# A change to a kernel

A Trainium2 kernel in raw Bass. Each change is traced through the code before it is run; then its result is given, and at the end why.

## The inputs

From the reference program:

~~~python
kernel_name = 'mk_cond_seq_d4_seqx_r4_c81b8e'
~~~

The reference program's inputs, by name, type and shape:

~~~text
x: float32 [4, 512, 288]
cond_1152: float32 [4, 288]
L0_cond_w_adaln: float32 [288, 1728]
L0_cond_b_adaln: float32 [1728]
L0_cond_w_qkv: float32 [288, 864]
L0_cond_b_qkv: float32 [864]
L0_cond_w_proj: float32 [288, 288]
L0_cond_b_proj: float32 [288]
L0_cond_w_gate: float32 [288, 4]
L0_cond_w1: float32 [4, 288, 1152]
L0_cond_b1: float32 [4, 1152]
L0_cond_w2: float32 [4, 1152, 288]
L0_cond_b2: float32 [4, 288]
L1_cond_P: float32 [288, 64]
L1_cond_W: float32 [2016, 288]
L1_cond_b: float32 [2016]
L2_cond_w_mod: float32 [288, 1728]
L2_cond_b_mod: float32 [1728]
L2_cond_w_qkv: float32 [288, 864]
L2_cond_b_qkv: float32 [864]
L2_cond_g_q: float32 [18]
L2_cond_g_k: float32 [18]
L2_cond_w_proj: float32 [288, 288]
L2_cond_b_proj: float32 [288]
L2_cond_w1: float32 [288, 1152]
L2_cond_b1: float32 [1152]
L2_cond_w2: float32 [1152, 288]
L2_cond_b2: float32 [288]
L3_cond_W_qkv: float32 [288, 864]
L3_cond_b_qkv: float32 [864]
L3_cond_W_proj: float32 [288, 288]
L3_cond_b_proj: float32 [288]
L3_cond_W_fc1: float32 [288, 1152]
L3_cond_b_fc1: float32 [1152]
L3_cond_W_fc2: float32 [1152, 288]
L3_cond_b_fc2: float32 [288]
L3_cond_W_ada: float32 [288, 1728]
L3_cond_b_ada: float32 [1728]
~~~

## The kernel

This version passes the check below. Parts that the changes do not touch are left out, as marked.

~~~python
from contextlib import ExitStack
import numpy as np
import concourse.bass as bass
from concourse import mybir
F32 = mybir.dt.float32
BF16 = mybir.dt.bfloat16
ALU = mybir.AluOpType
ACT = mybir.ActivationFunctionType
AX_X = mybir.AxisListType.X
P = 128
B, N, C = 4, 512, 288
TB = N // P
NT = B * TB
CH = 96
NC3 = C // CH
NH, HD = 16, C // 16
G = 4
NG = NH // G
GW = G * HD
HP = 32
# ... lines 21 to 25 left out
KM = 6 * HD
KS = KM + 3
SCALE = float(HD) ** -0.5
# ... lines 29 to 34 stand in the diff
A_KP = A_V + 2 * TB * G * HP * 4
# ... lines 36 to 43 stand in the diff
M_HID = 0
M_W1 = MH * N * 4
# ... lines 46 to 51 left out
class Signal:
    def __init__(self, sem, per):
        self.sem, self.per = sem, per
    def at(self, turn, k):
        return turn * self.per + (k + CREDIT)
def host_constants():
    r = np.arange(D)
    eye = np.eye(P, dtype=np.float32)
# ... lines 60 to 65 stand in the diff
        m = ((r[:, None] // (2 * b) == r[None] // (2 * b)) & (r[:, None] // b < r[None] // b))
        up.append(m)
# ... lines 68 to 72 left out
    sign = np.where(r[None] > r[:, None], 1.0, -1.0).astype(np.float32)
    halves = np.broadcast_to(2.0 ** -np.arange(SQUARINGS), (D, SQUARINGS)).astype(np.float32)
    over_k = np.broadcast_to(1.0 / np.arange(TAYLOR, 0, -1), (D, TAYLOR)).astype(np.float32)
    e = np.arange(E)
# ... lines 77 to 83 stand in the diff
        def sb(name, shape, dt=F32):
            return ctx.enter_context(nc.sbuf_tensor(name, shape, dt))
        def sem(name):
            return ctx.enter_context(nc.semaphore(name))
        signals = {"pe": [], "act": [], "dve": [], "pool": []}
        def signal(owner, name, per):
            s = Signal(sem(name), per)
            signals[owner].append(s)
            return s
        def grant_credit(eng, owner):
            for s in signals[owner]:
                eng.sem_inc(s.sem, CREDIT)
# ... lines 96 to 99 left out
        g_qk = sb("g_qk", [P, 2 * C])
        gates = sb("gates", [P, B, 2, C])
        xhat = sb("xhat", [P, TB, C])
        hT = sb("hT", [CH, NC3, N])
        h2T = sb("h2T", [CH, NC3, B * N])
        tmp = sb("tmp", [P, 2, C])
# ... lines 106 to 111 stand in the diff
        silu = sb("silu", [CH, NC3, B])
        silu_t = sb("silu_t", [CH, NC3, B])
        mod_bias = sb("mod_bias", [CH, 3, 4 * NC3])
# ... lines 115 to 117 left out
        var_eps = sb("var_eps", [P, 2, TB])
        rstd = sb("rstd", [P, TB])
        consts = sb("consts", [P, 2 * TB])
        half = sb("half", [D, 1])
        mx = sb("mx", [P, TB * G])
# ... lines 123 to 130 stand in the diff
        w_a = sb("w_a", [P, W_BYTES // 4])
        arena = sb("arena", [P, A_END // 4])
        assert I_BS + D * D * 4 <= A_END and M_W1 + 6 * C * NC3 * 4 + 2 * C * 4 <= M_LIN
        def at(base, n, dt=F32, p=P):
            a = arena[0:p, base // 4:base // 4 + (n * (2 if dt == BF16 else 4) + 3) // 4]
            return a.bitcast(BF16) if dt == BF16 else a
        qkv = at(A_QKV, TB * 3 * C).rearrange("p (t c) -> p t c", t=TB)
        vg = [at(A_V + i * TB * G * HP * 4, TB * G * HP).rearrange("p (t c) -> p t c", t=TB) for i in range(2)]
        kp = [at(A_KP + i * TB * G * 224, TB * G * 112, BF16).rearrange("p (h c) -> p h c", c=112) for i in range(2)]
        qp = [at(A_QP + i * TB * G * 224, TB * G * 112, BF16).rearrange("p (h c) -> p h c", c=112) for i in range(2)]
        SPL = TB * GW * 8
# ... lines 142 to 149 stand in the diff
        rD = at(A_RD, N)
        hid = at(M_HID, MH * N).rearrange("p (m n) -> p m n", m=MH)
# ... lines 152 to 170 left out
        small = lin(16 * D + C + SQUARINGS + TAYLOR)
# ... lines 172 to 204 left out
        psS = ctx.enter_context(nc.psum_tensor("psS", [P, 4, 512], F32))
        psM = ctx.enter_context(nc.psum_tensor("psM", [P, 2, 512], F32))
        psO = ctx.enter_context(nc.psum_tensor("psO", [P, 512], F32))
# ... lines 208 to 214 stand in the diff
        s_x = sem("x_loaded")
        s_attw = [sem(f"attention_weights_loaded_{l}") for l in range(3)]
# ... lines 217 to 224 left out
        s_init = sem("constant_tiles_set")
# ... lines 226 to 234 left out
        s_top_in = sem("top2_exp_asked")
        s_modstep = sem("mod_steps")
# ... lines 237 to 242 stand in the diff
        ln_stats = signal("dve", "ln_stats", TB)
        ln_mv = signal("dve", "ln_meanvar", TB)
        ln_eps = signal("pool", "ln_var_eps", 1)
        ln_rstd = signal("pool", "ln_rstd", 1)
# ... lines 247 to 262 stand in the diff
        max_mm = signal("pe", "max_scores", 16 * NG)
        max_done = signal("dve", "max_taken", 16 * NG)
        mparts = signal("dve", "max_split_steps", 3 * NG)
        m_ready = signal("dve", "max_parts_ready", NG)
        s_mm = signal("pe", "scores_ready", 8 * NG)
# ... lines 268 to 275 stand in the diff
        x1_ready = signal("dve", "x_after_attention", TB)
        gate_mm = signal("pe", "gate_product", 1)
# ... lines 278 to 301 left out
        rt_mm = signal("pe", "rotation_product", TB)
        rt_add = signal("dve", "rotation_added", TB)
# ... lines 304 to 309 stand in the diff
            def load_attention(l):
                n = LAYERS[l]
                sp.dma_start(w_qkv[:, :, :], dram[n + "_w_qkv"].rearrange("(c p) n -> p c n", p=CH)).then_inc(s_attw[l], 16)
                sp.dma_start(w_proj[:, :, :], dram[n + "_w_proj"]).then_inc(s_attw[l], 16)
                sp.dma_start(b_qkv[:, :], dram[n + "_b_qkv"].partition_broadcast(P)).then_inc(s_attw[l], 16)
            def load_mod(l):
                n = LAYERS[l]
                sp.dma_start(w_mod, dram[n + "_w_mod"].rearrange("(c p) n -> p c n", p=CH)).then_inc(s_modw[l], 16)
                for i, k in ((0, 2), (1, 5)):
                    sp.dma_start(gate_bias[:, i, :], dram[n + "_b_mod"][k * C:(k + 1) * C].partition_broadcast(P)).then_inc(s_modw[l], 16)
            def load_expert(l, e):
                n, q = LAYERS[l], WSET[l] + e
                w1, w2, b2, b1 = experts[e % 2]
                sp.dma_start(w1, dram[n + "_w1"][e].rearrange("(c p) n -> p c n", p=CH)).then_inc(s_mlpw[q], 16)
                sp.dma_start(w2, dram[n + "_w2"][e].rearrange("(m p) n -> p m n", p=P)).then_inc(s_mlpw[q], 16)
                sp.dma_start(b2, dram[n + "_b2"][e].partition_broadcast(P)).then_inc(s_mlpw[q], 16)
                sp.dma_start(b1, dram[n + "_b1"][e]).then_inc(s_mlpw[q], 16)
            sp.dma_start(cond[:, :, :], dram["cond"]).then_inc(s_start, 16)
            sp.dma_start(mod_bias[:, :, :], dram["mod_bias"]).then_inc(s_start, 16)
# ... lines 329 to 334 stand in the diff
            sp.dma_start(b_skew, dram["b_skew"].partition_broadcast(B)).then_inc(s_skew_b, 16)
            for i in range(8):
                if i >= 2:
                    sp.wait_ge(s_skew_mm, i - 1)
                sp.dma_start(w_skew[i % 2], dram["w_skew"][:, i * 512:(i + 1) * 512].rearrange("(c p) n -> p c n", p=CH)).then_inc(s_skew_w[i % 2], 16)
            load_expert(0, 0)
            sp.dma_start(w_gate[:, :, :], dram["w_gate"].rearrange("(c p) n -> p c n", p=CH)).then_inc(s_start, 16)
            sp.dma_start(g_qk[:, 0:C], dram["g_q"].partition_broadcast(P)).then_inc(s_start, 16)
            sp.dma_start(g_qk[:, C:2 * C], dram["g_k"].partition_broadcast(P)).then_inc(s_start, 16)
# ... lines 344 to 349 left out
            sp.dma_start(small, dram["c_small"]).then_inc(s_lin, 16)
# ... lines 351 to 370 left out
            for b in range(B):
                sp.wait_ge(x2_ready.sem, x2_ready.at(21 + b, 0))
                sp.dma_start(dram["out"][b].rearrange("(t p) c -> p t c", p=P), x[:, TB * b:TB * (b + 1), :]).then_inc(s_out, 16)
            sp.wait_ge(s_out, 16 * B)
        @block.gpsimd
        def _(pool):
            grant_credit(pool, "pool")
            def settle():
                pool.sem_inc(s_passed_pool, 1)
# ... lines 380 to 387 stand in the diff
                pool.wait_ge(ln_eps.sem, ln_eps.at(m, 1))
                pool.wait_ge(ln_xhat.sem, ln_xhat.at(m, 0))
                nc.gpsimd.tensor_tensor(rstd[:, :], var_eps[:, 0, :], consts[:, 0:TB], ALU.pow).then_inc(ln_rstd.sem, 1)
            def spread_silu(l):
# ... lines 392 to 430 stand in the diff
                pool.wait_ge(s_mod, 9 * (l + 1))
                if l == 0:
                    pool.wait_ge(s_skew_v, 8)
                for i in range(2):
                    v = vg[i].rearrange("p t (h c) -> p (t h) c", c=HP)
                    nc.gpsimd.memset(v[:, :, HD:HD + 1], 1.0)
                    nc.gpsimd.memset(v[:, :, HD + 1:HP], 0.0)
                    nc.gpsimd.memset(kp[i][:, :, KM:KS], 1.0).then_inc(s_init, 1)
# ... lines 439 to 445 stand in the diff
                pool.wait_ge(hh_mm.sem, hh_mm.at(j, 0))
                settle()
                nc.gpsimd.tensor_copy(pick[:, :], eye[0:D, bass.ds(j, 1)].to_broadcast([D, P])).then_inc(hh_pick.sem, 1)
                pool.wait_ge(hh_nrm2.sem, hh_nrm2.at(j, 1))
                nc.gpsimd.tensor_tensor(hs[:, 2:3], hs[:, 1:2], half[:, :], ALU.pow).then_inc(hh_nrm.sem, 1)
# ... lines 451 to 457 left out
        def _(act):
            grant_credit(act, "act")
            def modulate(m, b, kind):
                for c in range(NC3):
                    act.wait_ge(ln_T.sem, ln_T.at(m, c + 1))
                    nc.scalar.activation(hT[:, c, :], banks3[c][0:CH, :], ACT.Identity,
                                         bias=modT[:, kind, c, bass.ds(b, 1)],
# ... lines 465 to 487 stand in the diff
                                    act.wait_ge(av_done.sem, av_done.at(n, 4 * g + kb - 1))
                                act.wait_ge(s_mm.sem, s_mm.at(n, 8 * g + 2 * kb + h + 1))
# ... lines 490 to 499 stand in the diff
                with act.Fori(0, B) as b:
# ... lines 501 to 529 left out
        def _(dve):
            grant_credit(dve, "dve")
            v = nc.vector
            def settle():
                dve.sem_inc(s_passed_dve, 1)
            def layer_norm(m, b):
# ... lines 536 to 543 left out
                for t in range(TB):
                    v.tensor_scalar(xhat[:, t, :], x[:, b * TB + t, :], meanvar[:, t, 0:1], rstd[:, t:t + 1],
                                    ALU.subtract, ALU.mult).then_inc(ln_xhat.sem, 1)
            def qk_norm(b):
                heads = qkv[:, :, 0:2 * C].rearrange("p t (h c) -> p t h c", c=HD)
                sq = square.rearrange("p t (h c) -> p t h c", c=HD)
                def step(ins, k):
                    ins.then_inc(qkn.sem, 1)
                    dve.wait_ge(qkn.sem, qkn.at(b, k))
                def wide(a):
                    return a.unsqueeze(3).to_broadcast([P, TB, 2 * NH, HD])
# ... lines 555 to 558 left out
                last.then_inc(qkn.sem, 1)
                dve.wait_ge(qkn.sem, qkn.at(b, 3))
                v.tensor_tensor(square, qkv[:, :, 0:2 * C], qkv[:, :, 0:2 * C], ALU.mult).then_inc(sq_ready.sem, 1)
# ... lines 562 to 601 stand in the diff
                v.scalar_tensor_tensor(out=mrest[:, :], in0=mx[:, :], scalar=-1.0, in1=neg[0], op0=ALU.mult,
                                       op1=ALU.subtract).then_inc(mparts.sem, 1)
                dve.wait_ge(mparts.sem, mparts.at(n, 3 * g + 2))
# ... lines 605 to 619 stand in the diff
                    n = b + l * B
                    layer_norm(n * 2, b)
                    dve.wait_ge(v_staged.sem, v_staged.at(n, 0))
                    for i in range(2 * TB):
# ... lines 624 to 626 left out
                        v.tensor_tensor(qkv[:, t, h * w:(h + 1) * w], psS[:, i % 4, 0:w], b_qkv[:, h * w:(h + 1) * w],
                                        ALU.add).then_inc(qkv_ready.sem, 1)
# ... lines 629 to 643 stand in the diff
                        dve.wait_ge(proj_read.sem, proj_read.at(n, t + 1))
                        v.tensor_tensor(x[:, b * TB + t, :], x[:, b * TB + t, :], tmp[:, t % 2, :], ALU.add).then_inc(x1_ready.sem, 1)
# ... lines 646 to 652 left out
            def mlp_out(l, q, b, e):
                b2 = experts[e % 2][2]
                for t in range(TB):
                    xt = x[:, b * TB + t, :]
                    dve.wait_ge(f2_mm.sem, f2_mm.at(q, t + 1))
                    v.tensor_tensor(tmp[:, t % 2, :], psM[:, t % 2, 0:C], b2, ALU.add).then_inc(f2_read.sem, 1)
# ... lines 659 to 687 left out
                def step(ins):
                    count[0] += 1
                    ins.then_inc(s_top, 1)
                    dve.wait_ge(s_top, count[0])
# ... lines 692 to 721 left out
            def householder(j):
                col = pT_[:, bass.ds(j, C)]
                s = lambda i: hs[:, i:i + 1]
                done = [0]
                def step(ins):
                    done[0] += 1
                    ins.then_inc(hh_step.sem, 1)
                    return done[0]
# ... lines 730 to 753 left out
            def rotation():
                count = [0]
                def step(ins):
                    count[0] += 1
                    ins.then_inc(s_lin_dve, 1)
                    dve.wait_ge(s_lin_dve, count[0])
# ... lines 760 to 815 left out
                with dve.Fori(0, SQUARINGS) as i:
# ... lines 817 to 820 left out
                    v.scalar_tensor_tensor(out=ex, in0=ex_t, scalar=flags[:, bass.ds(i, 1)], in1=ex, op0=ALU.mult, op1=ALU.add).then_inc(sq_dve.sem, 1)
# ... lines 822 to 827 left out
                with dve.Fori(0, B) as b:
                    dve.wait_ge(rt_T.sem, rt_T.at(b, 0))
                    v.tensor_copy(xhat[:, :, :], x[:, bass.ds(b * TB, TB), :]).then_inc(rt_x.sem, 1)
                    dve.wait_ge(rt_z.sem, rt_z.at(b, 1))
                    v.tensor_copy(zT, psO[0:D, :]).then_inc(rt_zc.sem, 1)
                    for t in range(TB):
                        xt = x[:, b * TB + t, :]
# ... lines 835 to 841 stand in the diff
            dve.wait_ge(s_eye, 2)
            v.reciprocal(silu_t[:, :, :], silu_t[:, :, :]).then_inc(s_eye, 1)
# ... lines 844 to 847 left out
            for i in range(8):
                dve.wait_ge(s_skew_mm, i + 1)
                v.tensor_tensor(v_skew[:, i * 512:(i + 1) * 512], psS[0:B, i % 4, :], b_skew[:, i * 512:(i + 1) * 512],
                                ALU.add).then_inc(s_skew_v, 1)
            dve.wait_ge(s_skew_v, 8)
            dve.wait_ge(s_x, 16)
            dve.wait_ge(s_init, 4)
# ... lines 855 to 881 left out
        def _(pe):
            grant_credit(pe, "pe")
            mmul = nc.tensor.matmul
            def settle():
                pe.sem_inc(s_passed_pe, 1)
            def mods(l):
# ... lines 888 to 902 left out
                for i in range(2 * B):
                    if i >= 4:
                        pe.wait_ge(s_mod, 9 * l + 1 + i - 3)
                    col = (2, 5)[i % 2] * C
# ... lines 907 to 911 left out
            def transpose_rows(sig, turn):
                for c in range(NC3):
                    for t in range(TB):
                        last = nc.tensor.transpose(banks3[c][0:CH, t * P:(t + 1) * P], xhat[:, t, c * CH:(c + 1) * CH], eye[:, :])
                    last.then_inc(sig.sem, 1)
# ... lines 917 to 958 stand in the diff
                if kb == 0:
                    pe.wait_ge(v_staged.sem, v_staged.at(n, g + 1))
                    pe.wait_ge(o_raw.sem, o_raw.at(n, g))
                pe.wait_ge(exp_done.sem, exp_done.at(n, 2 * u + 2))
                for j in range(G):
# ... lines 964 to 973 stand in the diff
                    n = b + l * B
# ... lines 975 to 977 left out
                    pe.wait_ge(h_ready.sem, h_ready.at(n * 2, 0))
                    transpose_rows(ln_T, n * 2)
                    pe.wait_ge(h_ready.sem, h_ready.at(n * 2 + 1, 0))
                    pe.wait_ge(proj_read.sem, proj_read.at(n, 0))
                    for i in range(2 * TB):
                        t, h = divmod(i, 2)
                        w = 3 * C // 2
                        if i >= 4:
                            pe.wait_ge(qkv_ready.sem, qkv_ready.at(n, i - 3))
# ... lines 987 to 990 left out
                    for i in range(4):
# ... lines 992 to 1019 stand in the diff
                            last = mmul(psS[:, t, 0:C], oT[:, g, t * P:(t + 1) * P], w_proj[:, g, :], start=(g == 0), stop=(g == NG - 1))
# ... lines 1021 to 1023 left out
                    if l == 0:
                        pe.wait_ge(h_ready.sem, h_ready.at(n * 2 + 2, 0))
# ... lines 1026 to 1197 left out
def kernel(**inputs):
# ... lines 1199 to 1202 left out
    dram = {k[3:]: nc.dram_tensor(k, v.shape, F32, kind="ExternalInput").ap() for k, v in arrays.items()}
    dram["out"] = nc.dram_tensor("out_x", (B, N, C), F32, kind="ExternalOutput").ap()
# ... lines 1205 to 1207 left out
~~~

## The check

Each version is built for the chip and then run in the instruction-level simulator with its race detector on. The run must end, and the outputs must be finite and agree with the reference within bounds. A version can fail by a data race, a semaphore race, a deadlock, NaN or inf, wrong values, a read of memory that it has not written, or a refusal by the build. The simulator fills memory that was never written with NaN and refuses most reads of bytes that still belong to an earlier tile.

## Change 1, to the kernel above

~~~diff
--- before.py
+++ after.py
@@ -29,6 +29,10 @@
 EPS = 1e-6
 TAYLOR = 12
 SQUARINGS = 16
+SET_ORDER = [(0, 0), (0, 1), (0, 2), (0, 3), (1, 0), (1, 1), (0, 4), (0, 5), (1, 2), (1, 3)]
+for _g in range(NG - 1):
+    SET_ORDER += [(_g + 2, _i) for _i in range(4) if _g + 2 < NG] + [(_g + 1, 4), (_g + 1, 5)]
+SET_TURN = {_s: _k + 1 for _k, _s in enumerate(SET_ORDER)}
 CREDIT = 16
 A_QKV = 0
 A_V = A_QKV + TB * 3 * C * 4
@@ -36,8 +40,8 @@
 A_QP = A_KP + 2 * TB * G * 112 * 2
 A_SPL = A_QP + 2 * TB * G * 112 * 2
 A_KT = A_SPL + 2 * (TB * GW * 4 + 2 * TB * GW * 2)
-A_QT = A_KT + 2 * G * N * 2
-A_PT = A_QT + 2 * G * N * 2
+A_QT = A_KT + 3 * G * N * 2
+A_PT = A_QT + 3 * G * N * 2
 A_OT = A_PT + 2 * G * N * 4
 A_RD = A_OT + NG * N * 4
 A_END = A_RD + N * 4
@@ -60,6 +64,10 @@
     sel = np.zeros((P, P), np.float32)
     for j in range(G):
         sel[HP * j + HD, HP * j:HP * j + HP] = 1.0
+    gather = np.zeros((P, NG - 1, (NG - 1) * G), np.float32)
+    for g in range(NG - 1):
+        for j in range(G):
+            gather[HP * j + HD, g, G * g + j] = 1.0
     up, lo = [], []
     b = 1
     while b < D:
@@ -77,7 +85,7 @@
     before = np.broadcast_to((e[None] < e[:, None]).astype(np.float32).reshape(1, E * E), (P, E * E))
     above = (r[:, None] < r[None]).astype(np.float32)
     small = np.concatenate([masks.reshape(D, -1), below, from_diagonal, sign, halves, over_k, above, np.ones((D, D), np.float32)], 1)
-    return {"c_eye": eye, "c_sel": sel, "c_before": np.ascontiguousarray(before), "c_small": np.ascontiguousarray(small)}
+    return {"c_eye": eye, "c_sel": sel, "c_gather": gather, "c_before": np.ascontiguousarray(before), "c_small": np.ascontiguousarray(small)}
 def build(nc, dram):
     ctx = ExitStack()
     with ctx:
@@ -106,6 +114,7 @@
         eye = sb("eye", [P, P])
         eye16 = sb("eye16", [P, P], BF16)
         sel = sb("sel", [P, P])
+        gather = sb("gather", [P, NG - 1, (NG - 1) * G])
         before = sb("before", [P, E * E])
         w_gate = sb("w_gate", [CH, NC3, E])
         cond = sb("cond", [CH, NC3, B])
@@ -123,8 +132,7 @@
         mrest = sb("mrest", [P, TB * G])
         head_sum = sb("head_sum", [P, TB, 2 * NH])
         head_tmp = sb("head_tmp", [P, TB, 2 * NH])
-        head_exp = sb("head_exp", [P, TB, 2 * NH])
-        head_eps = sb("head_eps", [P, TB, 2 * NH])
+        head_inv = sb("head_inv", [P, TB, 2 * NH])
         logits = sb("logits", [P, NT, E])
         cw = sb("cw", [P, NT, E])
         A = sb("A", [D, B, D])
@@ -142,8 +150,8 @@
         rest = [at(A_SPL + i * SPL, TB * GW) for i in range(2)]
         part_h = [at(A_SPL + i * SPL + TB * GW * 4, TB * GW, BF16) for i in range(2)]
         part_m = [at(A_SPL + i * SPL + TB * GW * 6, TB * GW, BF16) for i in range(2)]
-        kT = [at(A_KT + i * G * N * 2, G * N, BF16).rearrange("p (h n) -> p h n", h=G) for i in range(2)]
-        qT = [at(A_QT + i * G * N * 2, G * N, BF16).rearrange("p (h n) -> p h n", h=G) for i in range(2)]
+        kT = [at(A_KT + i * G * N * 2, G * N, BF16).rearrange("p (h n) -> p h n", h=G) for i in range(3)]
+        qT = [at(A_QT + i * G * N * 2, G * N, BF16).rearrange("p (h n) -> p h n", h=G) for i in range(3)]
         pT = at(A_PT, 2 * G * N).rearrange("p (i n) -> p i n", i=2)
         square = at(A_PT, TB * 2 * C).rearrange("p (t c) -> p t c", t=TB)
         oT = at(A_OT, NG * N).rearrange("p (g n) -> p g n", g=NG)
@@ -208,7 +216,8 @@
         psT = ctx.enter_context(nc.psum_tensor("psT", [P, 512], F32))
         banks3 = [psT[:, :], psM[:, 0, :], psM[:, 1, :]]
         banks3_16 = [b.bitcast(BF16) for b in banks3]
-        SET_BANK = (0, 1, 2, 0, 0, 1)
+        def set_bank(g, i):
+            return (0, 1, 2, 0, 0, 2)[i] if g == 0 or i > 3 else 0
         scratch = nc.dram_tensor("skew_scratch", [B, D * D], F32, kind="Internal").ap()
         s_const = sem("constants_loaded")
         s_start = sem("start_inputs_loaded")
@@ -237,6 +246,7 @@
         s_passed_pool = sem("pool_waits_passed")
         s_passed_dve = sem("vector_waits_passed")
         s_passed_pe = sem("tensor_waits_passed")
+        s_passed_act = sem("scalar_waits_passed")
         s_eye = sem("eye16_and_silu_steps")
         s_lin_dve = sem("rotation_vector_steps")
         s_lin_pe = sem("rotation_products")
@@ -247,16 +257,16 @@
         ln_xhat = signal("dve", "ln_normalised", TB)
         ln_T = signal("pe", "ln_transposed", NC3)
         h_ready = signal("act", "modulated", NC3)
-        h2_ready = signal("pool", "mlp_input_kept", 1)
+        h2_ready = signal("act", "mlp_input_kept", 1)
         qkv_mm = signal("pe", "qkv_product", 2 * TB)
         qkv_ready = signal("dve", "qkv_ready", 2 * TB)
-        qkn = signal("dve", "qk_norm_steps", 8)
-        sq_ready = signal("dve", "qk_squares", 2)
-        qkn_eps = signal("pool", "qk_var_eps", 1)
-        qkn_rstd = signal("pool", "qk_rstd", 1)
-        split = signal("dve", "split_steps", 6 * NG)
+        qkn = signal("dve", "qk_norm_steps", 9)
+        sq_ready = signal("dve", "qk_squares", 3)
+        qkn_root = signal("act", "qk_deviation", 1)
+        split_step = signal("dve", "split_steps", 6 * NG)
         split_ready = signal("dve", "split_ready", 2 * NG)
-        rep_done = signal("pool", "parts_stacked", 2 * NG)
+        rep_first = signal("act", "first_parts_stacked", 2)
+        rep_done = signal("pool", "parts_stacked", 2 * NG - 2)
         v_staged = signal("pool", "v_staged", NG)
         t_mm = signal("pe", "heads_transposed", 6 * NG)
         t_ev = signal("act", "heads_copied", 6 * NG)
@@ -268,8 +278,8 @@
         exp_done = signal("act", "exp_done", 8 * NG)
         av_done = signal("pe", "values_summed", 4 * NG)
         o_raw = signal("dve", "sums_copied", NG)
-        d_mm = signal("pe", "denominators_spread", NG)
-        recip = signal("dve", "denominators_inverted", NG)
+        d_mm = signal("pe", "denominators_moved", NG + 1)
+        recip = signal("dve", "denominators_inverted", 2)
         o_ready = signal("dve", "heads_ready", NG)
         proj_mm = signal("pe", "projected", TB)
         proj_read = signal("dve", "projection_gated", TB)
@@ -304,6 +314,12 @@
         ITER0 = (0, 4 * E, 4 * E + 4)
         NE = (E, 1, 1)
         WSET = (0, E, E + 1)
+        def stacked(part, parts, g, i, slots):
+            src = part[i].rearrange("p (h c) -> p h c", c=HD)
+            dst = parts[g % 2][:, :, 0:KM].rearrange("p h (s c) -> p h s c", c=HD)[:, :, slots, :]
+            return dst, src.unsqueeze(2).to_broadcast([P, TB * G, dst.shape[2], HD])
+        HIGH_SLOTS = (slice(0, 3), slice(1, 6, 2))
+        MIDDLE_SLOTS = (slice(3, 5), slice(2, 5, 2))
         block = ctx.enter_context(nc.Block())
         @block.sync
         def _(sp):
@@ -329,6 +345,7 @@
             sp.dma_start(eye[:, :], dram["c_eye"]).then_inc(s_const, 16)
             sp.dma_start(sel[:, :], dram["c_sel"]).then_inc(s_const, 16)
             sp.dma_start(before[:, :], dram["c_before"]).then_inc(s_const, 16)
+            sp.dma_start(gather[:, :, :], dram["c_gather"]).then_inc(s_const, 16)
             load_mod(0)
             sp.dma_start(x[:, :, :], dram["x"].rearrange("b (t p) c -> p (b t) c", p=P)).then_inc(s_x, 16)
             load_attention(0)
@@ -380,8 +397,8 @@
             nc.gpsimd.memset(consts[:, 0:TB], -0.5)
             nc.gpsimd.memset(consts[:, TB:2 * TB], EPS)
             nc.gpsimd.memset(half[:, :], 0.5)
-            nc.gpsimd.memset(head_exp[:, :, :], -0.5).then_inc(s_init, 1)
-            pool.wait_ge(s_init, 1)
+            nc.gpsimd.memset(var_eps[:, 1, :], EPS).then_inc(s_init, 2)
+            pool.wait_ge(s_init, 2)
             def ln_root(m):
                 pool.wait_ge(ln_mv.sem, ln_mv.at(m, TB))
                 nc.gpsimd.tensor_tensor(var_eps[:, 0, :], meanvar[:, :, 1], consts[:, TB:2 * TB], ALU.add).then_inc(ln_eps.sem, 1)
@@ -392,39 +409,34 @@
                 if l:
                     pool.wait_ge(f2_mm.sem, f2_mm.at(ITER0[l], 0))
                 nc.gpsimd.tensor_copy(silu_b, silu[:, :, :].rearrange("p c b -> p (c b)").unsqueeze(2).to_broadcast([CH, NC3 * B, P])).then_inc(s_silu_b, 1)
+            def stack(n, g, i):
+                pool.wait_ge(split_ready.sem, split_ready.at(n, 2 * g + i + 1))
+                settle()
+                nc.gpsimd.tensor_copy(*stacked(part_h, (kp, qp)[i], g, i, HIGH_SLOTS[i]))
+                nc.gpsimd.tensor_copy(*stacked(part_m, (kp, qp)[i], g, i, MIDDLE_SLOTS[i])).then_inc(rep_done.sem, 1)
+            def stage_values(n, g):
+                if g == 0:
+                    pool.wait_ge(qkv_ready.sem, qkv_ready.at(n, 2 * TB))
+                pool.wait_ge(av_done.sem, av_done.at(n, 4 * (g - 1)))
+                settle()
+                nc.gpsimd.tensor_copy(
+                    vg[g % 2].rearrange("p t (h c) -> p t h c", c=HP)[:, :, :, 0:HD],
+                    qkv[:, :, 2 * C + g * GW:2 * C + (g + 1) * GW].rearrange("p t (h c) -> p t h c", c=HD)).then_inc(v_staged.sem, 1)
             def attention(l):
                 with pool.Fori(0, B) as b:
                     n = b + l * B
                     ln_root(n * 2)
-                    if l == 1:
-                        pool.wait_ge(qkn.sem, qkn.at(b, 4))
-                        nc.gpsimd.tensor_tensor(head_tmp[:, :, :], head_tmp[:, :, :], eps_t[:, :, :], ALU.add).then_inc(qkn_eps.sem, 1)
-                        pool.wait_ge(qkn_eps.sem, qkn_eps.at(b, 1))
-                        nc.gpsimd.tensor_tensor(head_tmp[:, :, :], head_tmp[:, :, :], head_exp[:, :, :], ALU.pow).then_inc(qkn_rstd.sem, 1)
-                    for g in range(NG):
-                        for i, parts in ((0, kp), (1, qp)):
-                            pool.wait_ge(split_ready.sem, split_ready.at(n, 2 * g + i + 1))
-                            settle()
-                            def stack(part, slots):
-                                src = part[i].rearrange("p (h c) -> p h c", c=HD)
-                                dst = parts[g % 2][:, :, 0:KM].rearrange("p h (s c) -> p h s c", c=HD)[:, :, slots, :]
-                                k = dst.shape[2]
-                                return nc.gpsimd.tensor_copy(dst, src.unsqueeze(2).to_broadcast([P, TB * G, k, HD]))
-                            stack(part_h, slice(0, 3) if i == 0 else slice(1, 6, 2))
-                            stack(part_m, slice(3, 5) if i == 0 else slice(2, 5, 2)).then_inc(rep_done.sem, 1)
-                        pool.wait_ge(av_done.sem, av_done.at(n, 4 * (g - 1)))
-                        settle()
-                        nc.gpsimd.tensor_copy(
-                            vg[g % 2].rearrange("p t (h c) -> p t h c", c=HP)[:, :, :, 0:HD],
-                            qkv[:, :, 2 * C + g * GW:2 * C + (g + 1) * GW].rearrange("p t (h c) -> p t h c", c=HD)).then_inc(v_staged.sem, 1)
+                    for g, i in ((1, 0), (1, 1)):
+                        stack(n, g, i)
+                    for g in range(2):
+                        stage_values(n, g)
+                    stack(n, 2, 0)
+                    for g in range(2, NG):
+                        stack(n, g, 1)
+                        if g + 1 < NG:
+                            stack(n, g + 1, 0)
+                        stage_values(n, g)
                     ln_root(n * 2 + 1)
-                    pool.wait_ge(h_ready.sem, h_ready.at(n * 2 + 2, 0))
-                    settle()
-                    nc.gpsimd.tensor_copy(h2T[:, :, bass.ds(b * N, N)], hT[:, :, :]).then_inc(h2_ready.sem, 1)
-            nc.gpsimd.memset(var_eps[:, 1, :], EPS)
-            eps_t = head_eps
-            nc.gpsimd.memset(eps_t[:, :, :], EPS).then_inc(s_init, 1)
-            pool.wait_ge(s_init, 2)
             pool.wait_ge(s_silu, 1)
             spread_silu(0)
             def set_stage_constants(l):
@@ -439,7 +451,7 @@
             set_stage_constants(0)
             pool.wait_ge(s_skew_out, 16)
             attention(0)
-            pool.wait_ge(s_const, 48)
+            pool.wait_ge(s_const, 64)
             pool.wait_ge(x1_ready.sem, x1_ready.at(B, 0))
             pool.wait_ge(o_ready.sem, o_ready.at(B, 0))
             with pool.Fori(0, D) as j:
@@ -465,23 +477,27 @@
                                          scale=modT[:, kind + 1, c, bass.ds(b, 1)]).then_inc(h_ready.sem, 1)
             def copy_heads(n, g, i):
                 rows = KM if i in (2, 3) else KS
-                dst = (kT if i < 2 else qT)[g % 2]
-                act.wait_ge(t_mm.sem, t_mm.at(n, 6 * g + i + 1))
+                dst = (kT if i < 2 else qT)[g % 3]
+                act.wait_ge(t_mm.sem, t_mm.at(n, SET_TURN[g, i]))
                 h = i % 2
                 nc.scalar.activation(dst[0:rows, 2 * h:2 * h + 2, :],
-                                     banks3_16[SET_BANK[i]][0:rows, :].rearrange("p (h n) -> p h n", h=2),
+                                     banks3_16[set_bank(g, i)][0:rows, :].rearrange("p (h n) -> p h n", h=2),
                                      ACT.Copy).then_inc(t_ev.sem, 1)
             def attention(l):
                 with act.Fori(0, B) as b:
                     n = b + l * B
-                    act.wait_ge(h2_ready.sem, h2_ready.at(n, 0))
                     modulate(n * 2, b, 0)
-                    for i in range(6):
-                        copy_heads(n, 0, i)
+                    if l == 1:
+                        act.wait_ge(qkn.sem, qkn.at(b, 4))
+                        nc.scalar.activation(head_inv[:, :, :], head_tmp[:, :, :], ACT.Sqrt).then_inc(qkn_root.sem, 1)
+                    for i in range(2):
+                        act.wait_ge(split_ready.sem, split_ready.at(n, i + 1))
+                        for part, slots in ((part_h, HIGH_SLOTS[i]), (part_m, MIDDLE_SLOTS[i])):
+                            last = nc.scalar.activation(*stacked(part, (kp, qp)[i], 0, i, slots), ACT.Copy)
+                        last.then_inc(rep_first.sem, 1)
+                    for g, i in SET_ORDER[0:10]:
+                        copy_heads(n, g, i)
                     for g in range(NG):
-                        if g + 1 < NG:
-                            for i in range(4):
-                                copy_heads(n, g + 1, i)
                         for kb in range(TB):
                             for h in range(2):
                                 if h == 0:
@@ -490,10 +506,15 @@
                                 nc.scalar.activation(pT[:, kb % 2, 1024 * h:1024 * (h + 1)],
                                                      psS[:, 2 * h:2 * h + 2, :].rearrange("p a n -> p (a n)"),
                                                      ACT.Exp, scale=SCALE).then_inc(exp_done.sem, 1)
+                            if g + 2 < NG:
+                                copy_heads(n, g + 2, kb)
                         if g + 1 < NG:
                             for i in (4, 5):
                                 copy_heads(n, g + 1, i)
                     modulate(n * 2 + 1, b, 2)
+                    act.wait_ge(h_ready.sem, h_ready.at(n * 2 + 2, 0))
+                    act.sem_inc(s_passed_act, 1)
+                    nc.scalar.activation(h2T[:, :, bass.ds(b * N, N)], hT[:, :, :], ACT.Copy).then_inc(h2_ready.sem, 1)
             def mlp(l, e):
                 b1 = experts[e % 2][3]
                 act.wait_ge(s_mlpw[WSET[l] + e], 64)
@@ -562,40 +583,48 @@
                 dve.wait_ge(sq_ready.sem, sq_ready.at(b, 1))
                 v.tensor_reduce(head_sum[:, :, :], sq, AX_X, ALU.add).then_inc(sq_ready.sem, 1)
                 dve.wait_ge(sq_ready.sem, sq_ready.at(b, 2))
-                v.tensor_scalar(head_tmp[:, :, :], head_sum[:, :, :], 1.0 / HD, None, ALU.mult).then_inc(qkn.sem, 1)
+                v.tensor_scalar(head_tmp[:, :, :], head_sum[:, :, :], 1.0 / HD, EPS, ALU.mult, ALU.add).then_inc(qkn.sem, 1)
                 v.tensor_tensor(qkv[:, :, 0:2 * C], qkv[:, :, 0:2 * C],
-                                g_qk[:, :].unsqueeze(1).to_broadcast([P, TB, 2 * C]), ALU.mult).then_inc(qkn.sem, 1)
-                dve.wait_ge(qkn.sem, qkn.at(b, 5))
-                dve.wait_ge(qkn_rstd.sem, qkn_rstd.at(b, 1))
+                                g_qk[:, :].unsqueeze(1).to_broadcast([P, TB, 2 * C]), ALU.mult)
+                dve.wait_ge(qkn_root.sem, qkn_root.at(b, 1))
+                step(v.reciprocal(head_inv[:, :, :], head_inv[:, :, :]), 5)
+                step(v.tensor_tensor(head_tmp[:, :, :], head_tmp[:, :, :], head_inv[:, :, :], ALU.mult), 6)
+                step(v.tensor_tensor(head_tmp[:, :, :], head_tmp[:, :, :], head_inv[:, :, :], ALU.mult), 7)
+                step(v.tensor_scalar(head_tmp[:, :, :], head_tmp[:, :, :], -0.5, 1.5, ALU.mult, ALU.add), 8)
+                v.tensor_tensor(head_inv[:, :, :], head_tmp[:, :, :], head_inv[:, :, :], ALU.mult).then_inc(sq_ready.sem, 1)
+                dve.wait_ge(sq_ready.sem, sq_ready.at(b, 3))
                 for t in range(TB):
-                    last = v.tensor_tensor(heads[:, t], heads[:, t], wide(head_tmp[:, :, :])[:, t], ALU.mult)
+                    last = v.tensor_tensor(heads[:, t], heads[:, t], wide(head_inv[:, :, :])[:, t], ALU.mult)
                 last.then_inc(qkn.sem, 1)
-                dve.wait_ge(qkn.sem, qkn.at(b, 6))
-                dve.sem_inc(qkn.sem, 2)
-            def split_group(n, g):
-                for i, (parts, col, low) in enumerate(((kp, C, 5), (qp, 0, 0))):
-                    src = qkv[:, :, col + g * GW:col + (g + 1) * GW]
-                    r = rest[i].rearrange("p (t c) -> p t c", t=TB)
-                    h = part_h[i].rearrange("p (t c) -> p t c", t=TB)
-                    k0 = 6 * g + 3 * i
-                    dve.wait_ge(rep_done.sem, rep_done.at(n, 2 * (g - 1) + i + 1))
-                    v.tensor_copy(h, src).then_inc(split.sem, 1)
-                    dve.wait_ge(split.sem, split.at(n, k0 + 1))
-                    v.tensor_tensor(r, src, h, ALU.subtract).then_inc(split.sem, 1)
-                    dve.wait_ge(split.sem, split.at(n, k0 + 2))
-                    v.tensor_copy(part_m[i], rest[i]).then_inc(split.sem, 1)
-                    dve.wait_ge(t_mm.sem, t_mm.at(n, 6 * (g - 1)))
-                    dve.wait_ge(split.sem, split.at(n, k0 + 3))
-                    v.tensor_tensor(parts[g % 2][:, :, low * HD:(low + 1) * HD], rest[i].rearrange("p (h c) -> p h c", c=HD),
-                                    part_m[i].rearrange("p (h c) -> p h c", c=HD), ALU.subtract).then_inc(split_ready.sem, 1)
+                dve.wait_ge(qkn.sem, qkn.at(b, 9))
+            def split(n, g, i):
+                parts, col, low = ((kp, C, 5), (qp, 0, 0))[i]
+                src = qkv[:, :, col + g * GW:col + (g + 1) * GW]
+                r = rest[i].rearrange("p (t c) -> p t c", t=TB)
+                h = part_h[i].rearrange("p (t c) -> p t c", t=TB)
+                k0 = 6 * g + 3 * i
+                if g == 1:
+                    dve.wait_ge(rep_first.sem, rep_first.at(n, i + 1))
+                else:
+                    dve.wait_ge(rep_done.sem, rep_done.at(n, 2 * (g - 2) + i + 1 if g else 0))
+                v.tensor_copy(h, src).then_inc(split_step.sem, 1)
+                dve.wait_ge(split_step.sem, split_step.at(n, k0 + 1))
+                v.tensor_tensor(r, src, h, ALU.subtract).then_inc(split_step.sem, 1)
+                dve.wait_ge(split_step.sem, split_step.at(n, k0 + 2))
+                v.tensor_copy(part_m[i], rest[i]).then_inc(split_step.sem, 1)
+                dve.wait_ge(t_mm.sem, t_mm.at(n, SET_TURN[g - 2, 5 if i else 1] if g >= 2 else 0))
+                dve.wait_ge(split_step.sem, split_step.at(n, k0 + 3))
+                v.tensor_tensor(parts[g % 2][:, :, low * HD:(low + 1) * HD], rest[i].rearrange("p (h c) -> p h c", c=HD),
+                                part_m[i].rearrange("p (h c) -> p h c", c=HD), ALU.subtract).then_inc(split_ready.sem, 1)
             def maxima(n, g):
                 for j in range(G):
+                    if j == 2 and g + 2 < NG:
+                        split(n, g + 2, 0)
                     for t in range(TB):
                         i = 16 * g + 4 * j + t
                         dve.wait_ge(max_mm.sem, max_mm.at(n, i + 1))
                         v.tensor_reduce(mx[:, t * G + j:t * G + j + 1], psM[:, t % 2, :], AX_X, ALU.max).then_inc(max_done.sem, 1)
                 neg = [qp[g % 2][:, :, KM + i] for i in range(3)]
-                dve.wait_ge(rep_done.sem, rep_done.at(n, 2 * g + 2))
                 dve.wait_ge(max_done.sem, max_done.at(n, 16 * (g + 1)))
                 v.tensor_scalar(neg[0], mx[:, :], -1.0, None, ALU.mult).then_inc(mparts.sem, 1)
                 dve.wait_ge(mparts.sem, mparts.at(n, 3 * g + 1))
@@ -605,15 +634,22 @@
                 v.tensor_copy(neg[1], mrest[:, :]).then_inc(mparts.sem, 1)
                 dve.wait_ge(mparts.sem, mparts.at(n, 3 * g + 3))
                 v.tensor_tensor(neg[2], mrest[:, :], neg[1], ALU.subtract).then_inc(m_ready.sem, 1)
-            def close_group(n, g):
+            def keep_sums(n, g):
                 if g == 0:
                     dve.wait_ge(proj_mm.sem, proj_mm.at(n, 0))
                 dve.wait_ge(av_done.sem, av_done.at(n, 4 * g + 4))
                 v.tensor_copy(oT[:, g, :], psO[:, :]).then_inc(o_raw.sem, 1)
-                dve.wait_ge(d_mm.sem, d_mm.at(n, g + 1))
+            def divide_first_groups(n):
+                dve.wait_ge(d_mm.sem, d_mm.at(n, 1))
+                v.reciprocal(rD[0:(NG - 1) * G], psM[0:(NG - 1) * G, 0, :]).then_inc(recip.sem, 1)
+                for g in range(NG - 1):
+                    dve.wait_ge(d_mm.sem, d_mm.at(n, 2 + g))
+                    v.tensor_tensor(oT[:, g, :], oT[:, g, :], banks3[(2, 0, 1)[g]], ALU.mult).then_inc(o_ready.sem, 1)
+            def divide_last_group(n):
+                dve.wait_ge(d_mm.sem, d_mm.at(n, NG + 1))
                 v.reciprocal(rD, psM[:, 1, :]).then_inc(recip.sem, 1)
-                dve.wait_ge(recip.sem, recip.at(n, g + 1))
-                v.tensor_tensor(oT[:, g, :], oT[:, g, :], rD, ALU.mult).then_inc(o_ready.sem, 1)
+                dve.wait_ge(recip.sem, recip.at(n, 2))
+                v.tensor_tensor(oT[:, NG - 1, :], oT[:, NG - 1, :], rD, ALU.mult).then_inc(o_ready.sem, 1)
             def attention(l):
                 dve.wait_ge(s_attw[l], 48)
                 with dve.Fori(0, B) as b:
@@ -629,15 +665,18 @@
                     dve.wait_ge(qkv_ready.sem, qkv_ready.at(n, 2 * TB))
                     if l == 1:
                         qk_norm(b)
-                    split_group(n, 0)
-                    split_group(n, 1)
+                    for g, i in ((0, 0), (0, 1), (1, 0), (1, 1)):
+                        split(n, g, i)
                     maxima(n, 0)
                     for g in range(NG):
                         if g + 2 < NG:
-                            split_group(n, g + 2)
+                            split(n, g + 2, 1)
                         if g + 1 < NG:
                             maxima(n, g + 1)
-                        close_group(n, g)
+                        else:
+                            divide_first_groups(n)
+                        keep_sums(n, g)
+                    divide_last_group(n)
                     for t in range(TB):
                         dve.wait_ge(proj_mm.sem, proj_mm.at(n, t + 1))
                         v.tensor_tensor(tmp[:, t % 2, :], psS[:, t, 0:C], gates[:, b, 0, :], ALU.mult).then_inc(proj_read.sem, 1)
@@ -835,7 +874,7 @@
                         dve.wait_ge(rt_mm.sem, rt_mm.at(b, t + 1))
                         v.tensor_tensor(xt, psS[:, t, 0:C], xt, ALU.add).then_inc(rt_add.sem, 1)
                 dve.wait_ge(rt_add.sem, rt_add.at(B, 0))
-            dve.wait_ge(s_const, 48)
+            dve.wait_ge(s_const, 64)
             v.tensor_copy(eye16[:, :], eye[:, :]).then_inc(s_eye, 1)
             dve.wait_ge(s_exp0, 1)
             v.tensor_scalar(silu_t[:, :, :], silu_t[:, :, :], 1.0, None, ALU.add).then_inc(s_eye, 1)
@@ -917,42 +956,42 @@
             def transpose_heads(n, g, i):
                 rows = KM if i in (2, 3) else KS
                 src = (kp if i < 2 else qp)[g % 2]
-                if i == 0:
-                    pe.wait_ge(t_ev.sem, t_ev.at(n, 6 * g - 1))
-                    pe.wait_ge(rep_done.sem, rep_done.at(n, 2 * g + 1))
-                elif i == 1:
-                    pe.wait_ge(t_ev.sem, t_ev.at(n, 6 * g))
-                elif i == 2:
-                    pe.wait_ge(recip.sem, recip.at(n, g - 1))
-                    pe.wait_ge(rep_done.sem, rep_done.at(n, 2 * g + 2))
-                elif i == 3:
-                    pe.wait_ge(t_ev.sem, t_ev.at(n, 6 * g + 1))
+                turn = SET_TURN[g, i]
+                earlier = [k for k in range(1, turn) if set_bank(*SET_ORDER[k - 1]) == set_bank(g, i)]
+                if earlier:
+                    pe.wait_ge(t_ev.sem, t_ev.at(n, earlier[-1]))
+                if i in (0, 2):
+                    if g == 0:
+                        pe.wait_ge(rep_first.sem, rep_first.at(n, i // 2 + 1))
+                    else:
+                        pe.wait_ge(rep_done.sem, rep_done.at(n, 2 * (g - 1) + i // 2 + 1))
                 elif i == 4:
-                    pe.wait_ge(t_ev.sem, t_ev.at(n, 6 * g + 4))
                     pe.wait_ge(m_ready.sem, m_ready.at(n, g + 1))
                 for hh in range(2):
                     for t in range(TB):
                         o = (hh * TB + t) * P
-                        last = nc.tensor.transpose(banks3_16[SET_BANK[i]][0:rows, o:o + P],
+                        last = nc.tensor.transpose(banks3_16[set_bank(g, i)][0:rows, o:o + P],
                                                    src[:, t * G + 2 * (i % 2) + hh, 0:rows], eye16[:, :])
                 last.then_inc(t_mm.sem, 1)
-            def max_scores(n, g, j):
-                for t in range(TB):
+            def max_scores(n, g, j, tiles=range(TB)):
+                for t in tiles:
                     i = 16 * g + 4 * j + t
-                    if j == 0 and t < 2:
-                        pe.wait_ge(t_ev.sem, t_ev.at(n, 6 * g + 4))
-                    else:
+                    if j == 0 and t == 0:
+                        pe.wait_ge(t_ev.sem, t_ev.at(n, SET_TURN[g, 3]))
+                    if j == 0 and t == 1 and g:
+                        pe.wait_ge(t_ev.sem, t_ev.at(n, SET_TURN[g - 1, 5]))
+                    if j or t > 1:
                         pe.wait_ge(max_done.sem, max_done.at(n, i - 1))
-                    mmul(psM[:, t % 2, :], qT[g % 2][0:KM, j, t * P:(t + 1) * P], kT[g % 2][0:KM, j, :],
+                    mmul(psM[:, t % 2, :], qT[g % 3][0:KM, j, t * P:(t + 1) * P], kT[g % 3][0:KM, j, :],
                          start=True, stop=True).then_inc(max_mm.sem, 1)
             def scores(n, g, kb, h):
                 i = 8 * g + 2 * kb + h
-                if i % 8 == 0:
-                    pe.wait_ge(t_ev.sem, t_ev.at(n, 6 * g + 6))
+                if kb == 0:
+                    pe.wait_ge(t_ev.sem, t_ev.at(n, SET_TURN[g, 4 + h]))
                 pe.wait_ge(exp_done.sem, exp_done.at(n, i - 1))
                 for hh in range(2):
-                    last = mmul(psS[:, 2 * h + hh, :], kT[g % 2][0:KS, 2 * h + hh, kb * P:(kb + 1) * P],
-                                qT[g % 2][0:KS, 2 * h + hh, :], start=True, stop=True)
+                    last = mmul(psS[:, 2 * h + hh, :], kT[g % 3][0:KS, 2 * h + hh, kb * P:(kb + 1) * P],
+                                qT[g % 3][0:KS, 2 * h + hh, :], start=True, stop=True)
                 last.then_inc(s_mm.sem, 1)
             def values(n, g, kb):
                 u = 4 * g + kb
@@ -964,10 +1003,21 @@
                     last = mmul(psO[HP * j:HP * (j + 1), :], vg[g % 2][:, kb, HP * j:HP * (j + 1)],
                                 pT[:, kb % 2, j * N:(j + 1) * N], start=(kb == 0), stop=(kb == TB - 1))
                 last.then_inc(av_done.sem, 1)
-            def denominators(n, g):
-                pe.wait_ge(o_raw.sem, o_raw.at(n, g + 1))
-                pe.wait_ge(max_done.sem, max_done.at(n, 16 * min(g + 2, NG)))
-                mmul(psM[:, 1, :], sel[:, :], oT[:, g, :], start=True, stop=True).then_inc(d_mm.sem, 1)
+            def gather_denominators(n):
+                pe.wait_ge(o_raw.sem, o_raw.at(n, NG - 1))
+                for g in range(NG - 1):
+                    last = mmul(psM[0:(NG - 1) * G, 0, :], gather[:, g, :], oT[:, g, :], start=(g == 0), stop=(g == NG - 2))
+                last.then_inc(d_mm.sem, 1)
+            def spread_reciprocals(n):
+                pe.wait_ge(recip.sem, recip.at(n, 1))
+                k = (NG - 1) * G
+                for g in range(NG - 1):
+                    mmul(banks3[(2, 0, 1)[g]], eye[0:k, G * g:G * (g + 1)].unsqueeze(2).to_broadcast([k, G, HP]), rD[0:k],
+                         start=True, stop=True).then_inc(d_mm.sem, 1)
+            def last_denominators(n):
+                pe.wait_ge(o_raw.sem, o_raw.at(n, NG))
+                pe.wait_ge(o_ready.sem, o_ready.at(n, 1))
+                mmul(psM[:, 1, :], sel[:, :], oT[:, NG - 1, :], start=True, stop=True).then_inc(d_mm.sem, 1)
             def attention(l):
                 pe.wait_ge(s_attw[l], 48)
                 with pe.Fori(0, B) as b:
@@ -992,28 +1042,35 @@
                         transpose_heads(n, 0, i)
                     for j in range(G):
                         max_scores(n, 0, j)
-                    for i in (4, 5):
-                        transpose_heads(n, 0, i)
+                        if j >= 2:
+                            transpose_heads(n, 1, j - 2)
+                    for g, i in SET_ORDER[6:10]:
+                        transpose_heads(n, g, i)
                     pe.wait_ge(qkv_ready.sem, qkv_ready.at(n, 2 * TB))
                     for g in range(NG):
                         more = g + 1 < NG
-                        if more:
-                            for i in range(4):
-                                transpose_heads(n, g + 1, i)
                         for kb in range(TB):
-                            for h in range(2):
-                                scores(n, g, kb, h)
+                            scores(n, g, kb, 0)
                             if more:
-                                max_scores(n, g + 1, kb)
+                                max_scores(n, g + 1, kb, (0, 1))
+                            scores(n, g, kb, 1)
+                            if more:
+                                max_scores(n, g + 1, kb, (2,))
                             if kb:
                                 values(n, g, kb - 1)
+                            if g + 2 < NG:
+                                transpose_heads(n, g + 2, kb)
+                            if more:
+                                max_scores(n, g + 1, kb, (3,))
+                            elif kb == 0:
+                                gather_denominators(n)
+                            elif kb == 2:
+                                spread_reciprocals(n)
                         values(n, g, TB - 1)
                         if more:
                             for i in (4, 5):
-                                if i == 5:
-                                    pe.wait_ge(max_done.sem, max_done.at(n, 16 * (g + 2)))
                                 transpose_heads(n, g + 1, i)
-                        denominators(n, g)
+                    last_denominators(n)
                     pe.wait_ge(o_ready.sem, o_ready.at(n, NG))
                     for t in range(TB):
                         for g in range(NG):
~~~

### Trace

**Step 1. Hunks in order.**
- `SET_ORDER`/`SET_TURN` number the 24 transpose sets. `kT`/`qT` go from 2 to 3 slots, and the arena grows 8192 bytes.
- A constant `gather` is added, so `s_const` reaches 64. `head_exp`/`head_eps` give way to `head_inv`.
- `set_bank(g, i)` replaces `SET_BANK`.
- Signals: `qkn` 9, `sq_ready` 3, `qkn_root`, `rep_first` 2, `rep_done` 6, `d_mm` 5, `recip` 2. `h2_ready` moves to act.
- Pool: new stacking order, and it no longer does the qk-norm rstd work or the h2T copy.
- Act: Sqrt, group-0 stacking, earlier copies, h2T copy.
- DVE: Newton step, per-half `split`, deferred division.
- PE: new interleave, gathered denominators.

**Step 2. Do the turns match on PE and act?** NG=4. Turns 1-10 are (0,0..3),(1,0),(1,1),(0,4),(0,5),(1,2),(1,3). Then come 11-14 (2,0..3), 15-16 (1,4),(1,5), 17-20 (3,0..3), 21-22 (2,4),(2,5), 23-24 (3,4),(3,5). PE issues (1,0),(1,1) after `max_scores` j=2,3, then `SET_ORDER[6:10]`, then (g+2,kb) per kb and (g+1,4),(g+1,5) per group. Act copies in the same order. The total of 24 equals `6 * NG`.

**Step 3. Can a transpose overwrite a bank still being read?** Bank 0 is psT, 1 is psM[:,0], 2 is psM[:,1]. Each set waits for the copy of the last set in its bank: turn 4 waits t_ev 1, turn 5 waits 4, turn 8 waits 3, turn 16 waits 8. psM[:,1] also holds maxima. (g,5) follows (g,4), which waits `m_ready.at(n, g + 1)`, and `m_ready` comes after `max_done` 16(g+1). In the other direction, `max_scores(2,0)` t=0 waits t_ev 14 and t=1 waits `SET_TURN[1, 5]`=16. For g=0, t_ev 4 covers all three banks. Turns 1-3 follow `h_ready.at(n * 2 + 1, 0)`, so modulate has finished with the banks. No bank conflict remains here.

**Step 4. Are kp/qp and the split parts reused safely?**
- (2,0): rep_done 1 is stack(1,0), which frees part_h[0]; t_mm 2 frees kp[0].
- (2,1): rep_done 2; t_mm 8 covers every read of qp[0].
- (3,0): rep_done 3, t_mm 6. (3,1): rep_done 4, t_mm 16.
- Group 1 waits `rep_first`, because act read the group-0 parts; group 0 waits the previous turn's full rep_done and t_mm.

Pool increments rep_done in the order (1,0),(1,1),(2,0),(2,1),(3,0),(3,1), which is 6, and PE's `2 * (g - 1) + i // 2 + 1` gives 3 for (2,0) and 6 for (3,2).

The wait removed from `maxima` stood before the writes of the neg columns at KM and beyond. Stacking writes only `0:KM`, and max_mm already follows the transposes of that stack. That removal leaves nothing open.

**Step 5. Does kT/qT with three slots hold?** Group 3 shares slot 0 with group 0. The copy of (3,0) waits t_mm 17, issued during PE's g=1, after all group-0 scores; the Trainium skill's TensorE page says matmuls complete in program order. The (g,4) copy overwrites qT only after m_ready, so the maxima products have already read it.

**Step 6. Is there a cycle?**
- DVE's split(2,0) inside maxima(0) needs rep_done 1 and t_mm 2, both earlier.
- PE's (2,2) at g=0, kb=2 needs rep_done 4, from split(2,1) after maxima(0), which needs t_mm 8, issued before PE's loop.
- Pool reaches stack(2,0) after `stage_values` 0 and 1, which wait only on earlier turns and on qkv_ready.
- split(3,0) in maxima(1) needs rep_done 3.
- split(3,1) needs t_mm 16: (1,4) needs m_ready 2, from maxima(1), already past.
- (3,2) needs rep_done 6: Pool first stages group 2, needing av_done 4, reached in PE's g=0.
- Act's exp at (1,0) waits av_done 3, and scores wait one earlier exp.

Every wait points backward.

**Step 7. The tail.** At g=3, kb=0, gather waits o_raw 3 (keep_sums(2), needing av_done 12, reached at the end of PE's g=2). psM[:,0] is free because (3,4) waited m_ready 4. d_mm becomes 1; DVE inverts 12 rows; recip 1. At kb=2 the spread writes banks 2, 0, 1. scores(3,0,h) waited t_ev 23 and 24, freeing banks 0 and 2, and recip 1 frees bank 1. d_mm 2, 3, 4 release the three multiplies. DVE reaches keep_sums(3) afterwards, and values(3,3) does not depend on it. `last_denominators` waits o_raw 4 and o_ready 1, so bank 2 has been read. d_mm 5 then orders the rD overwrite after the spread's reads. The counts 5, 2 and 4 fit their signals.

**Step 8. Values and operands of the tail.** `gather` picks row 32j+18 into column 4g+j, which matches the ones column at HD. vg's zero columns keep the remaining psO rows finite. The spread's stationary operand `eye[0:k, G*g:G*(g+1)].unsqueeze(2).to_broadcast([k, G, HP])` has partition step one and later steps 1 and 0, giving 128 columns; the SBUF page allows later element steps. Row 32j+r receives rD[4g+j]. Contraction is over 12 written rows. Each DVE multiply has at most one PSUM input. Whether the builder takes a step-0 stationary operand is not stated by the Trainium skill; the shape agrees.

**Step 9. qk norm.** Increments run 4 (variance plus EPS), 5, 6, 7, 8 and the final 9. Act's Sqrt waits qkn 4, and DVE waits `qkn_root` before inverting and before overwriting head_tmp. y(1.5 − 0.5vy²) is the Newton step for v^-0.5, so it repairs Sqrt's table error. The unsignalled g_qk multiply precedes signalled DVE operations, and its result is read only after sq_ready 3, which stands for earlier work on the strict FIFO that the PSUM page gives VectorE.

**Step 10. Act additions.** Stacking reads parts after split_ready, which itself follows the previous turn's t_mm. K slots 0:3 and 3:5 plus low 5, and q slots 1,3,5 and 2,4 plus low 0, tile all six. The last of the two copies carries `rep_first`, and ScalarE is FIFO. The h2T copy waits its own h_ready; the next modulate is on the same queue, which covers the dropped h2_ready wait. `h2_ready` has one owner, act, which grants its credit.

**Step 11. Start-up and space.** s_init gets 2, 1, 1, matching DVE's wait for 4. Removed pool waits: stage_values now waits qkv_ready itself. DVE's `s_const` 64 precedes its attention signals, so PE's first `gather` read is ordered behind the load. Pool's `s_const` wait is raised to 64 too; any other would stand in unprinted lines. The SBUF total cannot be formed; A_END is 88064 bytes, up 8192.

**Step 12. Weighing.** No printed line yields a fault. The riskiest new access is the spread into psT, psM[:,1] and psM[:,0]; it is closed by `pe.wait_ge(t_ev.sem, t_ev.at(n, SET_TURN[g, 4 + h]))` and `pe.wait_ge(recip.sem, recip.at(n, 1))`. Remaining doubt lies in the broadcast stationary operand, the unseen space total and unseen `s_const` waits. The forecast is a pass.

Verdict before the run: it passes the check (chance of passing: 80 in 100).

### Result

The version was refused by the build.

~~~text
AssertionError: matmul: the stationary operand (lhsT) lowers to [[128, 12], [1, 4], [0, 32]], which must be a [K, M] pattern with exactly one free dimension (got 3 dims including the partition dim); slice or rearrange lhsT so its free dims merge (the compiler back end: "RHS AP can only have one free dimension")
  line 920, in build: @block.tensor
  line 1198, in _: attention(0)
  line 1068, in attention: spread_reciprocals(n)
  line 1015, in spread_reciprocals: mmul(banks3[(2, 0, 1)[g]], eye[0:k, G * g:G * (g + 1)].unsqueeze(2).to_broadcast([k, G, HP]), rD[0:k],
~~~

## Trying a fix

The message's pattern is the operand of `spread_reciprocals`: 12 partitions with eye's row step 128, then 4 columns at step 1, then HP = 32 repeats at step 0. `unsqueeze(2).to_broadcast([k, G, HP])` makes two free dimensions, and steps 1 and 0 cannot merge, while this stationary operand may have one. Step 8 only doubted this and weighed it as legal. One repair is to store the repeated columns contiguously. The first 2C columns of `qkv` are free for this: `split(n, 3, 1)`, their last printed reader, has run, Pool reads only later columns, and DVE waits for the spread's products before it writes `qkv` again. This takes no space, load or count. The other printed stationary operands changed here, `gather[:, g, :]` and the `kT` and `qT` slices, have one free dimension.

~~~diff
--- before.py
+++ after.py
@@ -641,4 +641,7 @@
                 v.tensor_copy(oT[:, g, :], psO[:, :]).then_inc(o_raw.sem, 1)
             def divide_first_groups(n):
+                k = (NG - 1) * G
+                v.tensor_copy(qkv[0:k, 0, 0:k * HP].rearrange("p (h c) -> p h c", c=HP),
+                              eye[0:k, 0:k].unsqueeze(2).to_broadcast([k, k, HP]))
                 dve.wait_ge(d_mm.sem, d_mm.at(n, 1))
                 v.reciprocal(rD[0:(NG - 1) * G], psM[0:(NG - 1) * G, 0, :]).then_inc(recip.sem, 1)
@@ -1013,5 +1016,5 @@
                 k = (NG - 1) * G
                 for g in range(NG - 1):
-                    mmul(banks3[(2, 0, 1)[g]], eye[0:k, G * g:G * (g + 1)].unsqueeze(2).to_broadcast([k, G, HP]), rD[0:k],
+                    mmul(banks3[(2, 0, 1)[g]], qkv[0:k, 0, P * g:P * (g + 1)], rD[0:k],
                          start=True, stop=True).then_inc(d_mm.sem, 1)
             def last_denominators(n):
~~~

Column 128g + 32j + r of the copy is one only in row 4g + j, so each 128-column slice equals the old operand with one free dimension. The reciprocal that follows on DVE signals `recip`, which PE awaits, and `d_mm` guards reuse. The unsignalled copy relies on in-order DVE completion, as other printed copies do. The main risks are an unprinted user of those arena bytes and a second fault behind the build refusal. Chance of passing: 80 in 100.

The patched version failed with a data race.

~~~text
RaceCondition: Single-core race (core 0)
WRITE(hT) without proper synchronization with prior op READ(hT) which is Activation instruction #68, but this WRITE is only synchronized with Activation instructions through #67.
Prior Instruction I-933 : ACT Activation out=[dt.float32@h2T_set:R[Activation_tmp_931][[6144, 96], [2048, 3], [1, 512]]] in=[dt.float32@hT_set:[[1536, 96], [1, 1536]], 0, 1, 0] func=ActivationFunctionType.Copy  update:S[mlp_input_kept]++1
Current Instruction I-544 : ACT Activation out=[dt.float32@hT_set:[[1536, 96], [1, 512]]] in=[dt.float32@psT_set:[[512, 96], [1, 512]], dt.float32@modT_set:R[Activation_tmp_536][[48, 96], [1, 1]], dt.float32@modT_set:R[Activation_tmp_542][[48, 96], [1, 1]], 0] func=ActivationFunctionType.Identity  update:S[modulated]++1
~~~

### A second try, on top of the first

The first fault is gone: the build accepts the new stationary operand, and a second fault, hidden by that refusal, now shows. The prior instruction is Activation #68, the change's Copy from `hT` to `h2T`, which raises `h2_ready`. The current one is the Identity of `modulate`, which writes `hT` from `psT`, as it does for the next turn. ACT is ordered only behind its own #67. Before the change, `act.wait_ge(h2_ready.sem, h2_ready.at(n, 0))` held that write back. The change moved the copy to ACT and dropped the wait; step 10 took the shared queue as enough, which the detector refuses. The repair must let ACT await the copy's completion before the next write, so the deleted line returns at its old place, where it also orders successive `h2T` writes.

~~~diff
--- before.py
+++ after.py
@@ -487,4 +487,5 @@
                 with act.Fori(0, B) as b:
                     n = b + l * B
+                    act.wait_ge(h2_ready.sem, h2_ready.at(n, 0))
                     modulate(n * 2, b, 0)
                     if l == 1:
~~~

ACT raises `h2_ready` once per turn above its credit of 16, so at turn n the wait for n + 16 is met exactly by the n earlier copies, and it cannot deadlock. The other reused buffers, `kT`, `head_inv`, the split parts and `rD`, are each released through a counted signal from their last reader. What remains is a later fault in turns not yet run, or an unprinted reader of `hT` or of the arena bytes. Chance of passing: 79 in 100.

The patched version passed the check.

The two patched versions differ only in the restored wait, so the race went with it; the build had already taken the stored spread operand, and the last run bears out its values. The patched version was not run on a chip. The patch cures both faults and keeps the change; it adds one DVE copy a turn and gives up ACT's freedom to start the next `modulate` before its `h2T` copy completes. In the first try, "as other printed copies do" is false: every other printed DVE copy raises a signal, and the unsignalled DVE instructions printed are multiplies in `qk_norm`.

## Why change 1 failed

The rule that decides the refusal comes from the build: outside the DoubleRow modes, a stationary operand lowers to exactly one free dimension. Two free dimensions merge only if the outer step equals the inner step times the inner count, and 1 is not 0 * 32. Before the change, `sel[:, :]` spread the denominators, a stored matrix whose columns need no broadcast.

The second rule comes from the race detector: an engine's write over bytes that its own earlier compute instruction read needs a wait or an explicit drain that covers that instruction's completion; a place later in the same queue is not enough. Before the change, the wait on `h2_ready` at the head of each turn protected `hT`.

On a chip. The build refuses this version, so no program exists and nothing reaches a chip.

The trace in hindsight. Step 8 went wrong. It counted "128 columns" and, though it left a doubt about the builder, weighed the operand as legal because "the SBUF page allows later element steps". That page describes how an operand encodes later dimensions; a matmul's stationary operand is narrower. "the shape agrees" compares an element count, which does not show that dimensions merge, although the step itself printed the steps 1 and 0.

Step 10 also went wrong: it let "the same queue" cover the dropped `h2_ready` wait. The first patched run refused that, and the patched version passed with the wait back.

Step 12's "No printed line yields a fault" is false for both reasons; it named the operand as remaining doubt, passed over the dropped wait, and forecast a pass.

To carry over. When a change gives a matmul outside the DoubleRow modes a broadcast or rearranged stationary operand, write out its [step, count] pairs and check that the free dimensions merge into one; the right number of columns is not enough. When a change moves a read onto the engine that later overwrites the bytes, keep a wait or an explicit drain that covers that read's completion.
